# A change to a kernel

A Trainium2 kernel in Tile. Each change is traced through the code before it is run; then its result is given, and at the end why.

## The inputs

The reference program's inputs, by name, type and shape:

~~~text
x: float32 [6250, 128]
src: int32 [100000]
dst: int32 [100000]
edge_type_32: int32 [100000]
node_type_16: int32 [6250]
L0_gnn_Wk: float32 [2, 16, 128, 128]
L0_gnn_Wq: float32 [2, 16, 128, 128]
L0_gnn_Wv: float32 [2, 16, 128, 128]
L0_gnn_Wa: float32 [2, 16, 128, 128]
L0_gnn_Watt: float32 [2, 8, 32, 16, 16]
L0_gnn_Wmsg: float32 [2, 8, 32, 16, 16]
L0_gnn_pri: float32 [2, 8, 32]
L0_gnn_skip: float32 [2, 16]
L0_gnn_ln_g: float32 [2, 128]
L0_gnn_ln_b: float32 [2, 128]
L0_gnn_ff_w: float32 [128, 128]
L0_gnn_ff_b: float32 [128]
~~~

## The kernel

This version passes the check below. Parts that the changes do not touch are left out, as marked.

~~~python
import itertools
from contextlib import ExitStack
import concourse.bass as bass
import concourse.tile as tile
from concourse import mybir
from concourse.bass import ds
from concourse.masks import make_identity
from concourse._compat import with_exitstack
# ... lines 9 to 14 stand in the diff
PSUM = bass.MemoryType.PSUM
DRAM = bass.MemoryType.DRAM
P = 128
J = 17
BIG = 1.0e30
LN_EPS = 1e-5
SB = 4
NC = 4
BINS = P // NC
# ... lines 24 to 63 left out
):
    nc = tc.nc
    N, D = out.shape
    NP = x.shape[0]
    NT = NP // P
    EC = src.shape[1]
    NCH = EC // J
    L, TY, _, _ = Wk.shape
    _, H, RT, HS, _ = Watt.shape
    HP = H // 2
    TG = RT // 16
    TC = TY // NC
    LOW = bins_of_degrees(P * EC / N)
# ... lines 77 to 83 left out
    KO = [sum(GB[:b]) for b in range(NB)]
# ... lines 85 to 88 left out
    PAD = P * EC + P
    STB0 = 4
    NEAR = 64
    assert D == P and H * HS == D and H == 8 and HS == 16 and EC % J == 0 and NP > N and L == 2
    assert max(KB) * H + P <= 512 and max(KB) <= P and min(KB) >= CH and NR >= NP and NB <= P and TY == NC * TC
    WIN = SB * P
    LO, HI = windows_of_types(N, NP - N, TY, WIN)
    WC = max(HI[t] - LO[t] for t in range(TY)) + WIN
# ... lines 97 to 100 left out
    tabs = [dram.tile([NP * RT, 2 * D], F32, name=f"tab{l}") for l in range(L)]
# ... lines 102 to 122 left out
    wkqv = wts.tile([P, 3, TY, D], F32, name="wkqv")
    wq0 = wts.tile([P, TY, D], F32, name="wq0")
    wa = wts.tile([P, TY, D], F32, name="wa")
    bdk = wts.tile([P, RT, 2 * HS], F32, name="bdk")
    bdv = wts.tile([P, RT, 2 * HS], F32, name="bdv")
    prit = wts.tile([P, RT], F32, name="prit")
# ... lines 129 to 135 left out
    def load_edge_weights(l):
        nc.vector.memset(bdk, 0.0)
        nc.vector.memset(bdv, 0.0)
        for h in range(H):
            s = slice(h * HS, (h + 1) * HS)
            c = slice((h % 2) * HS, (h % 2 + 1) * HS)
# ... lines 142 to 144 left out
            (nc.scalar if l else nc.sync).dma_start(prit[s, :],
                                                    pri[l, h:h + 1, :].to_broadcast([HS, RT]))
    def scale_edge_weights():
        first = nc.vector.tensor_scalar(prit, prit, 1.0 / float(HS) ** 0.5, None, op0=ALU.mult)
        nc.vector.tensor_tensor(bdk, bdk, prit.unsqueeze(2).to_broadcast([P, RT, 2 * HS]),
                                op=ALU.mult)
        return first
# ... lines 152 to 192 left out
    on = On()
    def rows(ap, i0, k):
        return ap[i0 * P:(i0 + k) * P, :].rearrange("(i p) d -> p i d", p=P)
    def masked(pool, types, ntb, hT, n):
        for t in types:
            xm = pool.tile([P, SB * P], F32, name="xm", bufs=TC)
            on.vector.scalar_tensor_tensor(xm[:, :n], ntb[:, :n], float(t), hT[:, :n],
                                           op0=ALU.is_equal, op1=ALU.mult)
# ... lines 201 to 206 left out
        some = 2 if len(types) > TC else TC
# ... lines 208 to 221 left out
    def table_block(pool, ps_pool, kT, vT, i, share, bufs, store, w=1):
        for tg in range(TG):
            tt = slice(tg * 16, (tg + 1) * 16)
            st = pool.tile([P, 16, 2 * D], F32, name="st", bufs=bufs)
            for half, (yT, bd) in enumerate(((kT, bdk), (vT, bdv))):
                for hp in range(0, HP, w):
                    pt = ps_pool.tile([P, w, SB * P], F32, name="tb").rearrange(
                        "p b (t c) -> p b t c", t=16)
                    for b in range(w):
                        s = slice((hp + b) * 2 * HS, (hp + b + 1) * 2 * HS)
# ... lines 232 to 234 left out
                    c0 = half * D + hp * 2 * HS
                    to = st[:, :, c0:c0 + w * 2 * HS].rearrange("p t (b c) -> p b t c", b=w)
                    if hp in share:
                        nc.vector.tensor_copy(to, pt)
                    else:
                        stream[nc.scalar] = nc.scalar.copy(to, pt)
                yield
            store(tg, st)
    prep = ctx.enter_context(ExitStack())
    pp = prep.enter_context(tc.tile_pool(name="prep", bufs=1))
    pp2 = prep.enter_context(tc.tile_pool(name="prep2", bufs=2))
    pps = prep.enter_context(tc.tile_pool(name="prep_ps", bufs=1, space=PSUM))
    dsti = pp.tile([P, EC], I32, name="dsti")
    srci = pp.tile([P, EC], I32, name="srci")
    eti = pp.tile([P, EC], I32, name="eti")
    kvi = pp.tile([P, EC], I32, name="kvi")
    nxt = pp.tile([P, 1], I32, name="nxt")
    nti = pp.tile([P, NT], I32, name="nti")
    ntr = pp.tile([NT, P], I32, name="ntr")
    nc.sync.dma_start(ntr, ntype.rearrange("(i p) -> i p", p=P))
    nc.sync.dma_start(dsti, dst[0:P])
    nc.sync.dma_start(nxt, dst[1:P + 1, 0:1])
    nc.sync.dma_start(srci, src)
    nc.sync.dma_start(eti, etype)
# ... lines 259 to 265 left out
    colf = pp.tile([P, P], F32, name="colf")
    rowf = pp.tile([P, 1], F32, name="rowf")
    nc.gpsimd.iota(colf, pattern=[[1, P]], base=0, channel_multiplier=0,
                   allow_small_or_imprecise_dtypes=True)
    nc.gpsimd.iota(rowf, pattern=[[0, 1]], base=0, channel_multiplier=1,
# ... lines 271 to 275 left out
    tp = prep.enter_context(tc.tile_pool(name="tp", bufs=2))
    tnb = prep.enter_context(tc.tile_pool(name="tnb", bufs=7, space=PSUM))
    base_t = pp.tile([P, 2, TY], F32, name="base_t")
    for t in range(TY):
        nc.gpsimd.memset(base_t[:, 0, t:t + 1], float(LO[t]))
        nc.gpsimd.memset(base_t[:, 1, t:t + 1], float(HI[t] - LO[t]))
    caps = pp.tile([P, BINS], F32, name="caps")
    rooms = [P * sum(1 for k in OWN_SLOTS if j == BINS - 1 or k >= LOW + BINS - 1 - j)
             for j in range(BINS)]
# ... lines 285 to 290 stand in the diff
    nc.vector.tensor_copy(ntrf, ntr)
    nt_ps = pps.tile([P, NT], F32, name="ps")
    nc.tensor.transpose(nt_ps, ntrf, ident[:NT, :NT])
    above = pp.tile([P, P], F32, name="above")
    nc.vector.tensor_scalar(above, colf, rowf, None, op0=ALU.is_gt)
    above_b = pp.tile([P, P], BF16, name="above_b")
    nc.vector.tensor_copy(above_b, above)
    upto_b = pp.tile([P, P], BF16, name="upto_b")
# ... lines 299 to 301 left out
    ntf = pp.tile([P, NT], F32, name="ntf")
    nc.vector.tensor_copy(ntf, nt_ps)
    ty1 = tp.tile([P, TY, NT], BF16, name="ty1", tag="st", bufs=STB0)
    nc.vector.tensor_tensor(ty1, ntf.unsqueeze(1).to_broadcast([P, TY, NT]),
                            colf[:, :TY].unsqueeze(2).to_broadcast([P, TY, NT]), op=ALU.is_equal)
    ty1f = ty1.rearrange("p t i -> p (t i)")
    sums_t = tp.tile([P, 4, wide], F32, name="sums_t", tag="st", bufs=STB0)
    cnt_t, run_t, at_t, got_t = (sums_t[:, i] for i in range(4))
    ones = pp.tile([P, P], F32, name="ones")
    nc.vector.memset(ones, 1.0)
    colb = pp.tile([P, P], BF16, name="colb")
    nc.vector.tensor_copy(colb, colf)
    below = pp.tile([P, P], F32, name="below")
    nc.vector.tensor_scalar(below, colf, rowf, None, op0=ALU.is_lt)
    c_pss = [tnb.tile([P, SB * P], F32, name="tb") for _ in range(2)]
    b_pss = [tnb.tile([P, SB * P], F32, name="tb") for _ in range(2)]
    for m, pss in ((ones_b, c_pss), (upto_b, b_pss)):
        for h, ps in enumerate(pss):
# ... lines 320 to 326 stand in the diff
        nc.vector.tensor_tensor(at_t[:, h * half:(h + 1) * half],
                                run_t[:, h * half:(h + 1) * half], b_pss[h][:, :half], op=ALU.add)
    nc.vector.tensor_tensor(got_t, at_t, ty1f, op=ALU.mult)
    place = pp.tile([P, NT], F32, name="place")
    nc.vector.tensor_reduce(place, got_t.rearrange("p (t i) -> p i t", t=TY), axis=AX.X, op=ALU.add)
    placei = pp.tile([P, NT], I32, name="placei")
    nc.vector.tensor_copy(placei, place)
# ... lines 334 to 360 stand in the diff
    nc.vector.scalar_tensor_tensor(inv, inv2[:, 0], float(P), inv2[:, 1], op0=ALU.mult, op1=ALU.add)
    def spans(t):
        end = min(-(-(HI[t] + WIN) // P), NT)
        return LO[t] // P, end, (LO[t + 1] if t + 1 < TY else NT * P) // P
    XB = max(spans(t)[1] - (spans(t - 1)[1] if t else spans(t)[0]) for t in range(TY))
    fetched = []
    def fetch(t):
        old = spans(t - 1)[1] if t else spans(t)[0]
        n = spans(t)[1] - old
        xg = tp.tile([P, XB, D], F32, name="xg", bufs=2) if n else None
        for i in range(n):
            nc.gpsimd.indirect_dma_start(
                out=xg[:, i, :], out_offset=None, in_=x,
                in_offset=bass.IndirectOffsetOnAxis(ap=inv[:, old + i:old + i + 1], axis=0))
        fetched.append(xg)
    fetch(0)
    falls = pp.tile([P, EC], F32, name="falls", tag="lo")
    nc.vector.tensor_tensor(falls[:, :EC - 1], dsti[:, :EC - 1], dsti[:, 1:], op=ALU.is_gt)
    nc.vector.tensor_tensor(falls[:, EC - 1:], dsti[:, EC - 1:], nxt, op=ALU.is_gt)
    nfalls = pp.tile([P, 2], F32, name="nfalls")
    nc.vector.tensor_reduce(nfalls[:, 0:1], falls, axis=AX.X, op=ALU.add)
    lowest = pp.tile([P, 1], F32, name="lowest")
    nc.vector.tensor_copy(lowest, dsti[:, 0:1])
    nc.vector.tensor_scalar(nfalls[:, 1:2], dsti[:, EC - 1:], lowest, None, op0=ALU.subtract)
    nc.vector.tensor_scalar(nfalls[:, 1:2], nfalls[:, 1:2], float(NEAR), None, op0=ALU.is_ge)
    nc.vector.tensor_tensor(nfalls[:, 0:1], nfalls[:, 0:1], nfalls[:, 1:2], op=ALU.max)
    nf_ps = pps.tile([P, 1], F32, name="ps")
    nc.tensor.matmul(nf_ps, ones, nfalls[:, 0:1], start=True, stop=True)
# ... lines 389 to 425 stand in the diff
        nc.sync.dma_start(sk, skip[l:l + 1, :].to_broadcast([P, TY]))
# ... lines 427 to 432 stand in the diff
        tot = pp.tile([P, NT], F32, name="tot")
        yield
        nc.vector.tensor_copy(tot, tot_ps)
        pre_ps = pps.tile([P, NT], F32, name="ps")
        nc.tensor.matmul(pre_ps, above, deg, start=True, stop=True)
        ptr = pp.tile([P, NT], F32, name="ptr")
        yield
        nc.vector.tensor_tensor_scan(ptr, ones[:, :NT], tot, 0.0, op0=ALU.mult, op1=ALU.add)
        nc.vector.tensor_tensor(ptr, ptr, tot, op=ALU.subtract)
# ... lines 442 to 444 left out
    def degrees_any(got):
        loi = pp.tile([P, EC], I32, name="loi", tag="lo")
        hii = pp.tile([P, EC], I32, name="hii", tag="srci")
        lob = pp.tile([P, EC], BF16, name="lob", tag="eti")
        hib = pp.tile([P, EC], BF16, name="hib", tag="onehot")
        nc.vector.tensor_single_scalar(loi, dsti, P - 1, op=ALU.bitwise_and)
        nc.vector.tensor_single_scalar(hii, dsti, 7, op=ALU.arith_shift_right)
# ... lines 452 to 454 left out
        for c in range(NCH):
            cols = slice(c * J, (c + 1) * J)
            ol = tp.tile([P, J, P], BF16, name="ol", tag="st", bufs=STB0)
            oh = tp.tile([P, J, NT], BF16, name="oh", tag="st", bufs=STB0)
            nc.vector.tensor_tensor(ol, lob[:, cols].unsqueeze(2).to_broadcast([P, J, P]),
                                    colb.unsqueeze(1).to_broadcast([P, J, P]), op=ALU.is_equal)
            nc.vector.tensor_tensor(oh, hib[:, cols].unsqueeze(2).to_broadcast([P, J, NT]),
                                    colb[:, :NT].unsqueeze(1).to_broadcast([P, J, NT]),
                                    op=ALU.is_equal)
            for j in range(J):
                nc.tensor.matmul(deg_ps, ol[:, j, :], oh[:, j, :],
                                 start=(c == 0 and j == 0), stop=(c == NCH - 1 and j == J - 1))
# ... lines 467 to 493 stand in the diff
                colf.unsqueeze(1).to_broadcast([P, SB, P]), op=ALU.is_equal)
            oh = pp2.tile([P, SB, NT], BF16, name="oh", tag="rh", bufs=1)
            nc.vector.tensor_tensor(
                oh, at[:, 1, sl].unsqueeze(2).to_broadcast([P, SB, NT]),
                colf[:, :NT].unsqueeze(1).to_broadcast([P, SB, NT]), op=ALU.is_equal)
# ... lines 499 to 505 stand in the diff
            c0, ol, ov = counted.pop(0)
            for c in range(SB):
                for i in range(2):
# ... lines 509 to 526 stand in the diff
        nc.vector.tensor_copy(deg, deg_ps)
        nc.vector.tensor_tensor(deg_far, deg_far, deg, op=ALU.subtract)
        nc.vector.scalar_tensor_tensor(deg, deg_far, far, deg, op0=ALU.mult, op1=ALU.add)
        yield from ordered(got, deg)
    unsorted = nc.values_load(nfi[0:1, 0:1], min_val=0, max_val=P * EC)
    cnt = dram.tile([NP + P, 1], I32, name="cnt")
    order = dram.tile([P * EC, 2], I32, name="order")
    with tc.If(unsorted > 0):
        found = []
        for _ in degrees_any(found):
            pass
        ptr = found[0][1]
# ... lines 539 to 541 left out
        with tc.For_i(0, EC, 1) as j:
            pair = pp.tile([P, 2], I32, name="pair")
            nc.vector.tensor_copy(pair[:, 0:1], dsti[:, ds(j, 1)])
            nc.vector.tensor_copy(pair[:, 1:2], kvi[:, ds(j, 1)])
            df = pp.tile([P, 1], F32, name="df")
            nc.vector.tensor_copy(df, pair[:, 0:1])
            c0 = pp.tile([P, 1], I32, name="c0")
            nc.gpsimd.indirect_dma_start(
                out=c0, out_offset=None, in_=cnt[:],
                in_offset=bass.IndirectOffsetOnAxis(ap=pair[:, 0:1], axis=0))
            dr_ps = pps.tile([P, P], F32, name="ps")
            nc.tensor.transpose(dr_ps, df.to_broadcast([P, P]), ident)
            same = pp.tile([P, P], F32, name="same")
            nc.vector.tensor_scalar(same, dr_ps, df, None, op0=ALU.is_equal)
            prior = pp.tile([P, P], F32, name="prior")
            nc.vector.tensor_tensor(prior, same, below, op=ALU.mult)
            n_same = pp.tile([P, 1], F32, name="n_same")
            nc.vector.tensor_reduce(n_same, same, axis=AX.X, op=ALU.add)
            n_prior = pp.tile([P, 1], F32, name="n_prior")
            nc.vector.tensor_reduce(n_prior, prior, axis=AX.X, op=ALU.add)
            c0f = pp.tile([P, 1], F32, name="c0f")
            nc.vector.tensor_copy(c0f, c0)
# ... lines 564 to 568 left out
            nc.vector.tensor_scalar(last, n_prior, 1.0, n_same, op0=ALU.add, op1=ALU.is_equal)
            spare = pp.tile([P, 1], F32, name="spare")
            nc.vector.tensor_scalar(spare, rowf, float(NP), None, op0=ALU.add)
            nc.vector.tensor_tensor(df, df, spare, op=ALU.subtract)
# ... lines 573 to 575 left out
            nc.gpsimd.indirect_dma_start(
                out=cnt[:], out_offset=bass.IndirectOffsetOnAxis(ap=to[:, 0:1], axis=0),
                in_=c1, in_offset=None)
            nc.gpsimd.indirect_dma_start(
                out=order[:], out_offset=bass.IndirectOffsetOnAxis(ap=pos[:, 0:1], axis=0),
                in_=pair, in_offset=None)
        both = tp.tile([P, EC, 2], I32, name="both", tag="st", bufs=STB0)
        nc.sync.dma_start(both, order.rearrange("(p j) c -> p j c", p=P))
        nc.vector.tensor_copy(dsti, both[:, :, 0])
        nc.vector.tensor_copy(kvi, both[:, :, 1])
    nc.sync.dma_start(kvs[:P * EC, 0].rearrange("(p j) -> p j", p=P), kvi)
    nc.sync.dma_start(kvs[P * EC:, :], zrow)
    for r in range(N * RT, NP * RT, P):
        n = min(P, NP * RT - r)
        nc.sync.dma_start(tabs[1][r:r + n, :], zeros[:n])
    with tc.manual_schedule(engines={mybir.EngineType.Pool, *engines}):
        def rank_order():
            found = []
            yield from degrees(found)
            deg, ptr = found[0]
            real = pp.tile([P, NT], F32, name="real")
            nc.vector.tensor_scalar(real, nodef, float(N), None, op0=ALU.is_lt)
            nc.vector.tensor_tensor(deg, deg, real, op=ALU.mult)
            clsi = pp.tile([P, NT], I32, name="clsi")
            nc.vector.tensor_single_scalar(clsi, nti, TC.bit_length() - 1,
                                           op=ALU.arith_shift_right)
            key = pp.tile([P, NT], F32, name="key")
            nc.vector.tensor_scalar(key, deg, float(LOW), 0.0, op0=ALU.subtract, op1=ALU.max)
            nc.vector.tensor_scalar(key, key, float(BINS - 1), float(BINS - 1),
                                    op0=ALU.min, op1=ALU.subtract)
            nc.vector.scalar_tensor_tensor(key, clsi, float(BINS), key,
                                           op0=ALU.mult, op1=ALU.subtract)
            none = pp.tile([P, NT], F32, name="none")
            nc.vector.tensor_scalar(none, real, -1.0, -float(NR + P), op0=ALU.add, op1=ALU.mult)
            nc.vector.tensor_tensor(key, key, none, op=ALU.add)
            def keys_of(i0, k):
                oc = pp2.tile([P, SB, P], BF16, name="keys", tag="oc")
                nc.vector.tensor_tensor(
                    oc[:, :k], key[:, i0:i0 + k].unsqueeze(2).to_broadcast([P, k, P]),
                    colf.unsqueeze(1).to_broadcast([P, k, P]), op=ALU.is_equal)
# ... lines 616 to 627 left out
            sums = pp.tile([P, 4, P], F32, name="keysums")
            many, upto, placed, limits = (sums[:, i] for i in range(4))
            def classes(of):
                return of.rearrange("p (c j) -> p c j", c=NC)
# ... lines 632 to 637 left out
            nc.vector.tensor_tensor(classes(placed)[:, :, 1:], classes(upto)[:, :, 1:],
                                    classes(upto)[:, :, :BINS - 1], op=ALU.subtract)
            nc.vector.scalar_tensor_tensor(limits, cls, float(CB * P), upto,
# ... lines 641 to 644 left out
            parti = pp2.tile([P, 2, P], I32, name="parti", tag="rl", bufs=1)
            nc.vector.tensor_single_scalar(parti[:, 0], placedi, P - 1, op=ALU.bitwise_and)
            nc.vector.tensor_tensor(parti[:, 1], placedi, parti[:, 0], op=ALU.subtract)
            minus = pp.tile([P, P], BF16, name="minus")
            nc.vector.tensor_scalar(minus, parti[:, 0], is_row[:, 0:1], None, op0=ALU.mult)
            nc.vector.scalar_tensor_tensor(minus, parti[:, 1], is_row[:, 1:2], minus,
# ... lines 651 to 653 left out
            nc.vector.tensor_tensor(past.rearrange("p j c -> p c j"), classes(many),
                                    classes(placed), op=ALU.subtract)
# ... lines 656 to 658 left out
            nc.vector.tensor_scalar(full, upto[:, P - 1:P], float(MB * P), None, op0=ALU.is_gt)
# ... lines 660 to 662 left out
            nc.vector.tensor_tensor(pastf, upto, pastf, op=ALU.subtract)
            shifts = placed
            nc.vector.scalar_tensor_tensor(classes(shifts), past.rearrange("p j c -> p c j"),
                                           float(MIXED0), classes(limits),
                                           op0=ALU.add, op1=ALU.subtract)
# ... lines 668 to 672 left out
            for i0, k in superblocks(NT):
# ... lines 674 to 685 left out
                nc.vector.tensor_reduce(here, oc[:, :k].rearrange("p k c -> p c k"), axis=AX.X,
                                        op=ALU.add)
                was, seen = seen, pp2.tile([P, P], BF16, name="seen")
# ... lines 689 to 692 left out
                for got, what in ((move, shifts), (room, limits)):
                    to = pp2.tile([P, SB, P], F32, name="rl", bufs=1)
                    nc.vector.tensor_tensor(to[:, :k], oc[:, :k],
                                            what.unsqueeze(1).to_broadcast([P, k, P]), op=ALU.mult)
                    nc.vector.tensor_reduce(got[:, i0:i0 + k], to[:, :k], axis=AX.X, op=ALU.add)
                    yield
                to = pp2.tile([P, SB, P], F32, name="rl", bufs=1)
                nc.vector.tensor_tensor(to[:, :k], oc[:, :k], c_ps[:, :k], op=ALU.mult)
                nc.vector.tensor_reduce(rank[:, i0:i0 + k], to[:, :k], axis=AX.X, op=ALU.add)
# ... lines 702 to 705 left out
            nc.vector.tensor_tensor(rank, rank, nodef, op=ALU.subtract)
# ... lines 707 to 711 left out
            nc.vector.tensor_single_scalar(parts[:, 0], ranki, P - 1, op=ALU.bitwise_and)
# ... lines 713 to 717 left out
            for c, what in enumerate((ptr, deg, nti)):
# ... lines 719 to 721 left out
            for i0, k in superblocks(NT):
                sl = slice(i0, i0 + k)
                ol = pp2.tile([P, SB, P], F32, name="rl", bufs=1)
                nc.vector.tensor_tensor(
                    ol[:, :k], partf[:, 0, sl].unsqueeze(2).to_broadcast([P, k, P]),
                    colf.unsqueeze(1).to_broadcast([P, k, P]), op=ALU.is_equal)
                oh = pp2.tile([P, SB, NB], F32, name="rh", bufs=1)
                nc.vector.tensor_tensor(
                    oh[:, :k], partf[:, 1, sl].unsqueeze(2).to_broadcast([P, k, NB]),
                    colf[:, :NB].unsqueeze(1).to_broadcast([P, k, NB]), op=ALU.is_equal)
                ov = pp2.tile([P, SB, 4, NB], F32, name="rv", bufs=1)
                nc.vector.tensor_tensor(
                    ov[:, :k], oh[:, :k].unsqueeze(2).to_broadcast([P, k, 4, NB]),
                    say[:, sl].unsqueeze(3).to_broadcast([P, k, 4, NB]), op=ALU.mult)
# ... lines 736 to 744 left out
            nc.vector.tensor_scalar(nonempty, degr, 0.0, None, op0=ALU.is_gt)
            gap = pp.tile([P, NB], F32, name="gap")
            nc.vector.tensor_scalar(gap, meta[:, 0], 0.0, float(NP + 1),
                                    op0=ALU.is_equal, op1=ALU.mult)
            nc.vector.tensor_tensor(meta[:, 0], meta[:, 0], gap, op=ALU.add)
            nc.vector.tensor_scalar(node, meta[:, 0], -1.0, None, op0=ALU.add)
            for tg in range(TG):
                nc.vector.tensor_scalar(row2[:, tg], meta[:, 0], float(TG), float(tg - TG),
                                        op0=ALU.mult, op1=ALU.add)
            some = pp.tile([P, NB], I32, name="some")
            nc.vector.tensor_scalar(some, meta[:, 0], -1.0, float(NP - 1),
# ... lines 756 to 762 left out
            yield "gathers"
            rest_at = []
            beside = limits_of(meta, full, rest_at)
            stored = []
            for i0, k in superblocks(NB):
                for b in range(i0, i0 + k):
                    nc.gpsimd.indirect_dma_start(
                        out=ell[:, KO[b]:KO[b] + (OWN if b == TOP else KB[b])], out_offset=None,
                        in_=kvs[:],
                        in_offset=bass.IndirectOffsetOnAxis(ap=start[:, b:b + 1], axis=0))
                    nc.vector.tensor_scalar(neg[:, NO[b]:NO[b] + KB[b]], colf[:, :KB[b]],
# ... lines 774 to 782 stand in the diff
                        out=xr[:, i, :], out_offset=None, in_=x,
                        in_offset=bass.IndirectOffsetOnAxis(ap=some[:, i0 + i:i0 + i + 1], axis=0))
                    if i % 2 or i == k - 1:
                        next(beside, None)
                        yield "gathers"
                stored.append((rows(xrd, i0, k), xr[:, :k]))
                if i0 <= TOP < i0 + k:
                    for _ in beside:
                        pass
# ... lines 792 to 798 stand in the diff
            nc.vector.tensor_scalar(past[:, 0:1], degr[:, TOP:TOP + 1], float(OWN), 0.0,
                                    op0=ALU.subtract, op1=ALU.max)
            many = pp.tile([P, 1], I32, name="many_rows")
            nc.vector.tensor_scalar(many, past[:, 0:1], float(REST - 1), None, op0=ALU.add)
            nc.vector.tensor_single_scalar(many, many, REST.bit_length() - 1,
                                           op=ALU.arith_shift_right)
            nc.vector.tensor_copy(past[:, 1:2], many)
            row_ps = pps.tile([P, 2], F32, name="ps")
# ... lines 807 to 809 left out
            ends = pp.tile([P, 2], F32, name="row_ends")
            nc.vector.tensor_copy(ends[:, 0:1], row_ps[:, 0:1])
            nc.vector.tensor_tensor(ends[:, 1:2], ends[:, 0:1], past[:, 1:2], op=ALU.add)
            crowd = pp.tile([P, 1], F32, name="crowd")
            nc.vector.tensor_scalar(crowd, row_ps[:, 1:2], float(P), None, op0=ALU.is_gt)
            nc.vector.tensor_scalar(rows_of, colf, ends[:, 0:1], None, op0=ALU.is_ge)
            nc.vector.scalar_tensor_tensor(rows_of, colf, ends[:, 1:2], rows_of,
                                           op0=ALU.is_lt, op1=ALU.mult)
            say = pp.tile([P, 2], F32, name="say_rows")
            nc.vector.tensor_scalar(say[:, 0:1], ends[:, 0:1], -float(REST), float(OWN),
                                    op0=ALU.mult, op1=ALU.add)
            nc.vector.tensor_tensor(say[:, 0:1], say[:, 0:1], meta[:, 1, TOP:TOP + 1], op=ALU.add)
            nc.vector.tensor_copy(say[:, 1:2], ends[:, 0:1])
# ... lines 823 to 830 left out
            at = pp.tile([P, 1], I32, name="rest_at")
            nc.vector.scalar_tensor_tensor(at, rowf, float(REST), got[:, 0:1],
                                           op0=ALU.mult, op1=ALU.add)
            rest_at.append(at)
            nc.vector.tensor_tensor(got[:, 1:2], rowf, got[:, 1:2], op=ALU.subtract)
            nc.vector.tensor_scalar(nth, colf[:, :RK], got[:, 1:2], None, op0=ALU.is_equal)
            yield
            onehot = pp.tile([P, NB, TY], F32, name="onehot")
            nc.vector.tensor_tensor(onehot, meta[:, 3].unsqueeze(2).to_broadcast([P, NB, TY]),
                                    colf[:, :TY].unsqueeze(1).to_broadcast([P, NB, TY]),
                                    op=ALU.is_equal)
            for l in range(L):
                sk = sks[l]
                oa = pp.tile([P, NB, TY], F32, name="oa", tag="srci")
                nc.vector.tensor_tensor(oa, onehot, sk.unsqueeze(1).to_broadcast([P, NB, TY]),
                                        op=ALU.mult)
                nc.vector.tensor_reduce(alpha[:, l], oa, axis=AX.X, op=ALU.add)
# ... lines 848 to 852 left out
            for b in range(NB):
                nc.vector.memset(room[:, b:b + 1], float(KB[b]))
# ... lines 855 to 857 left out
            nc.vector.tensor_tensor(room, degr, room, op=ALU.is_gt)
            nc.vector.tensor_reduce(two[:, 0:1], room, axis=AX.X, op=ALU.max)
            nc.vector.tensor_tensor(two[:, 0:1], two[:, 0:1], full, op=ALU.max)
            nc.vector.tensor_tensor(two[:, 0:1], two[:, 0:1], crowd, op=ALU.max)
            nc.vector.tensor_reduce(two[:, 1:2], degr, axis=AX.X, op=ALU.max)
# ... lines 863 to 866 left out
            nc.vector.tensor_reduce(most, two_ps, axis=AX.X, op=ALU.max)
# ... lines 868 to 870 left out
            nc.vector.tensor_tensor(over, mt_ps[:, 0:1], odd[0:1, :], op=ALU.max)
# ... lines 872 to 874 left out
        held = {}
        def first0(got):
            n = spans(0)[1]
            assert HI[0] == 0 and HI[1] <= WIN == n * P
            xg = fetched.pop(0)
            hT, kT, vT = (tp.tile([P, w], F32, name=name)
# ... lines 881 to 883 left out
            for i0, k in ((0, 1), (1, n - 1)):
                sl = slice(i0 * P, (i0 + k) * P)
                tr = tnb.tile([P, SB * P], F32, name="tb")
                for i in range(k):
                    nc.tensor.transpose(tr[:, i * P:(i + 1) * P], xg[:, i0 + i, :], ident)
                nc.scalar.copy(hT[:, sl], tr[:, :k * P])
                if i0:
                    yield
                for i, (yT, copy) in enumerate(((kT, nc.scalar.copy), (vT, nc.vector.tensor_copy))):
                    ps = tnb.tile([P, SB * P], F32, name="tb")
                    nc.tensor.matmul(ps[:, :k * P], wkqv[:, i, 0, :], hT[:, sl], start=True, stop=True)
                    put = copy(yT[:, sl], ps[:, :k * P])
# ... lines 896 to 901 stand in the diff
            n = b1 - old
            xg = fetched.pop(0)
            at = nc.values_load(shift_t[0:1, t:t + 1], engines=engines, min_val=0,
                                max_val=HI[t] - LO[t],
                                skip_runtime_bounds_check_because="held between 0 and the most")
            yield
            hT, kT, vT = (tp.tile([P, w], F32, name=name)
                          for name, w in (("hT", WB * P), ("kT", WC), ("vT", WC)))
            if t + 1 < TY and HI[t + 1] - LO[t] > WIN:
                for yT in (kT, vT):
                    nc.gpsimd.memset(yT[:, WIN:HI[t + 1] - LO[t]], 0.0)
            was = spans(t - 1)[0] * P
            for to, of, end in ((hT, held[0], old * P), (kT, held[1], HI[t]),
                                (vT, held[2], HI[t])):
                nc.vector.tensor_copy(to[:, :end - LO[t]], of[:, LO[t] - was:end - was])
            yield
            for i0 in range(0, n, SB):
                k = min(SB, n - i0)
                tr = tnb.tile([P, SB * P], F32, name="tb")
                for i in range(k):
                    nc.tensor.transpose(tr[:, i * P:(i + 1) * P], xg[:, i0 + i, :], ident)
                c0 = (old - b0 + i0) * P
                nc.scalar.copy(hT[:, c0:c0 + k * P], tr[:, :k * P])
                yield
            if b1 == NT and (b1 - b0) * P < HI[t] - LO[t] + WIN:
                nc.vector.memset(hT[:, (b1 - b0) * P:], 0.0)
            for i, yT in enumerate((kT, vT)):
                ps = tnb.tile([P, SB * P], F32, name="tb")
                nc.tensor.matmul(ps, wkqv[:, i, t, :], hT[:, ds(at, WIN)], start=True, stop=True)
                yield
                if i:
                    nc.vector.tensor_copy(yT[:, ds(at, WIN)], ps)
                else:
                    nc.scalar.copy(yT[:, ds(at, WIN)], ps)
# ... lines 936 to 941 left out
        def put0(st, tg, b):
            put = nc.gpsimd.indirect_dma_start(
                out=tabs[0].rearrange("(n t) c -> n (t c)", t=16),
                out_offset=bass.IndirectOffsetOnAxis(ap=rows1[:, tg, b:b + 1], axis=0),
                in_=st.rearrange("p t c -> p (t c)"), in_offset=None,
                bounds_check=NP * TG - 1, oob_is_err=False)
            for other in tables0:
                tc.declare_no_dep(put.ins, other.ins, reason="rows of other nodes")
# ... lines 950 to 954 left out
        for t in range(TY):
            b0, _, b1 = spans(t)
            beside = linears0(got, t + 1) if t + 1 < TY else iter(())
            if not t:
                beside = itertools.chain(first, beside)
            if t + 2 < TY:
                fetch(t + 2)
            for b in range(b0, b1):
                def store(tg, st, b=b):
                    put0(st, tg, b)
                share = (1, 3) if b == 0 or stage in ("gathers", "done") else ()
                for half, _ in enumerate(table_block(tp, tnb, *got[t], b - b0, share, STB0, store)):
# ... lines 967 to 974 left out
    def arm(fast):
# ... lines 976 to 981 left out
        ep = ctx2.enter_context(tc.tile_pool(name="ep", bufs=2))
# ... lines 983 to 988 left out
        if fast:
            mixed = [(NC * CB + i0, k, range(TY)) for i0, k in superblocks(MB)]
# ... lines 991 to 998 left out
        else:
            sbs = [(i0, k, range(TY)) for i0, k in superblocks(NB)]
# ... lines 1001 to 1007 left out
        def old_rows(of, i0, k):
            hr = npl.tile([P, SB, D], F32, name="hr", bufs=3 if fast else 1)
            nc.sync.dma_start(hr[:, :k], rows(of, i0, k))
            return hr
        def q_rows(ps, k, q):
            qT = npl.tile([P, SB * P], F32, name="qT", tag="th")
            on.scalar.copy(qT[:, :k * P], ps[:, :k * P])
# ... lines 1015 to 1017 left out
            on.scalar.copy(q, tq[:, :k * P].rearrange("p (i d) -> p i d", i=k))
# ... lines 1019 to 1028 left out
        def queries1(got, i0, k, types):
            hq = ep.tile([P, SB, 2, D], F32, name="hq", tag="st", bufs=STB)
# ... lines 1031 to 1033 left out
        def edges(l):
# ... lines 1035 to 1040 left out
            def tick(n):
# ... lines 1042 to 1046 left out
                for of in (work, pieces):
                    if of:
                        w = of[0]
                        w[2] += w[1] * n
                        while w[2] >= 1.0:
                            w[2] -= 1.0
                            if next(w[0], of) is of:
                                of.pop(0)
                                break
            def rush(of, gen):
                while any(w[0] is gen for w in of):
                    for _ in of.pop(0)[0]:
                        pass
            def leave():
                for r in results:
                    r[0] -= 1
                if results and results[0][0] <= 0:
                    put_out(*results.pop(0)[1])
            def slots(s):
                return sum(GB[b] for b in range(sbs[s][0], sbs[s][0] + sbs[s][1]))
            def query(s, i):
                if l == 0:
                    return got[s][0][:, i, :], None
                pair = tps.tile([P, 2, SB * P], F32, name="tb")
                nc.scalar.copy(pair[:, 1, :D], got[s][0][:, i, :])
                return pair[:, 1, :D], pair
            def moved(pair, by, what, to):
# ... lines 1074 to 1077 left out
                nc.scalar.copy(to, ps)
            def finished(s, i, chunks, kvt, a, pair, sums, den):
# ... lines 1080 to 1093 left out
                on.vector.tensor_reduce(m, av.rearrange("p k h -> p h k"), axis=AX.X, op=ALU.max)
                yield
                on.vector.tensor_tensor(av, av, m.unsqueeze(1).to_broadcast([P, K, H]),
                                        op=ALU.subtract)
# ... lines 1098 to 1107 left out
                on.vector.tensor_reduce(den[:, i, :], w.rearrange("p k h -> p h k"),
                                        axis=AX.X, op=ALU.add)
# ... lines 1110 to 1127 left out
                if rest is not None:
# ... lines 1129 to 1132 left out
                    on.vector.tensor_reduce(wr, wk.rearrange("p r c -> p c r"), axis=AX.X,
# ... lines 1134 to 1143 left out
                on.vector.tensor_reduce(sums[:, i, :], acc.rearrange("p k c -> p c k"),
                                        axis=AX.X, op=ALU.add)
                if rest is not None:
                    on.vector.tensor_tensor(sums[:, i, :], sums[:, i, :], rest[:, 2, :D],
                                            op=ALU.add)
                if i == k - 1:
                    spread(work, nodes(l, *sbs[s], sums, den, *got[s][1:], lambda gen: table(s, gen)),
# ... lines 1151 to 1168 left out
            for s, (i0, k, types) in enumerate(sbs):
# ... lines 1170 to 1174 left out
                sums = ep.tile([P, SB, D], F32, name="sums")
                den = ep.tile([P, SB, H], F32, name="den")
                for i in range(k):
# ... lines 1178 to 1194 left out
                    for j0, j1 in chunks:
# ... lines 1196 to 1198 left out
                        for j in range(j0, j1):
                            at = KO[b] + j
                            get = nc.gpsimd.indirect_dma_start(
                                out=kv[:, j - j0, :], out_offset=None, in_=tabs[l][:],
                                in_offset=bass.IndirectOffsetOnAxis(ap=ell[:, at:at + 1], axis=0))
                            if at % PAUSES == 0:
                                pause = ep.tile([P, PAUSES, 2, SB * H], BF16, name="pause", bufs=1)
                            for half in range(2):
                                nc.gpsimd.memset(pause[:, at % PAUSES, half], 0.0)
                            if l == 1:
                                for put in puts:
                                    tc.add_manual_dep(
# ... lines 1211 to 1213 left out
                                        reason="rows of the table")
# ... lines 1215 to 1219 left out
                        of = kv[:, 2, :D] if rest else q
                        stream[nc.vector] = nc.vector.tensor_tensor(
                            kk, kk, of.unsqueeze(1).to_broadcast([P, c, D]), op=ALU.mult)
# ... lines 1223 to 1226 left out
                        nc.vector.tensor_reduce(to, kk.rearrange("p k (h d) -> p k h d", h=H),
                                                axis=AX.X, op=ALU.add)
# ... lines 1229 to 1243 left out
                    before = finished(s, i, chunks, kvt, a, pair, sums, den)
# ... lines 1245 to 1247 left out
            while results:
                put_out(*results.pop(0)[1])
            while work or pieces or late:
                if late and not pieces:
                    later()
                for of in (work, pieces, pieces, pieces):
                    if of and next(of[0][0], of) is of:
                        of.pop(0)
            while results:
                put_out(*results.pop(0)[1])
# ... lines 1258 to 1272 left out
        def rstd_of(mv, k):
# ... lines 1274 to 1278 left out
            on.scalar.activation(rs[:, :k], rs[:, :k], AF.Exp, scale=-0.5)
# ... lines 1280 to 1297 left out
        def nodes(l, i0, k, types, sums, den, ntb, hr, table):
# ... lines 1299 to 1301 left out
            hag = yield from normalized(sums, den, i0, k)
# ... lines 1303 to 1309 left out
            on.scalar.activation(th[:, :n], y[:, :n], AF.Tanh, scale=0.5)
            hb = npl.tile([P, SB, D], F32, name="hb")
            for i in range(k):
                on.scalar.activation(hb[:, i, :], hr[:, i, :], AF.Copy,
                                     scale=beta[:, l, i0 + i:i0 + i + 1])
# ... lines 1315 to 1330 left out
            for i in range(k):
                on.vector.scalar_tensor_tensor(hs[:, i, :], hs[:, i, :], mv[:, i, 0:1], gt[:, l],
                                               op0=ALU.subtract, op1=ALU.mult)
# ... lines 1334 to 1342 left out
            if not last:
                if fast and i0 == sbs[0][0]:
                    scale_edge_weights()
                if fast and len(types) > TC:
                    h2 = npl.tile([P, SB * P], F32, name="h2", tag="hb")
                    on.scalar.copy(h2[:, :n], hT[:, :n])
# ... lines 1349 to 1351 left out
                    for js in ((0, 1), (2,)):
                        outs += [nps.tile([P, SB * P], F32, name="nb") for _ in js]
                        for t0 in range(0, TY, 2):
                            xms = list(masked(npl, types[t0:t0 + 2], ntb, h2, n))
                            yield
                            for t, xm in xms:
                                for j in js:
                                    on.tensor.matmul(outs[j][:, :n], wkqv[:, j, t, :], xm[:, :n],
                                                     start=(t == 0), stop=(t == TY - 1))
# ... lines 1361 to 1455 left out
        def edges_any(l):
            with tc.tile_pool(name="sp", bufs=1) as sp:
# ... lines 1458 to 1476 left out
                with tc.For_i(0, rounds, 1):
                    for b in range(NB):
# ... lines 1479 to 1492 left out
                        nc.vector.tensor_reduce(a, kv[:, :D].rearrange("p (h d) -> p h d", h=H),
                                                axis=AX.X, op=ALU.add)
# ... lines 1495 to 1599 left out
~~~

## The check

Each version is built for the chip and then run in the instruction-level simulator with its race detector on. The run must end, and the outputs must be finite and agree with the reference within bounds. A version can fail by a data race, a semaphore race, a deadlock, NaN or inf, wrong values, a read of memory that it has not written, or a refusal by the build. The simulator fills memory that was never written with NaN and refuses most reads of bytes that still belong to an earlier tile. Tile gives a tile its slot at its first write; tiles of one tag take their slots in the order in which the code first writes them, while other ready work may be reordered; a deadlock over slots is found when the kernel is built.

## Change 1, to the kernel above

~~~diff
--- before.py
+++ after.py
@@ -9,6 +9,7 @@
 F32 = mybir.dt.float32
 BF16 = mybir.dt.bfloat16
 I32 = mybir.dt.int32
+U32 = mybir.dt.uint32
 AF = mybir.ActivationFunctionType
 ALU = mybir.AluOpType
 AX = mybir.AxisListType
@@ -285,6 +286,12 @@
     for j in range(BINS):
         if j == 0 or rooms[j] != rooms[j - 1]:
             nc.gpsimd.memset(caps[:, j:], float(rooms[j]))
+    deg_far = pp.tile([P, NT], F32, name="deg_far")
+    nc.gpsimd.memset(deg_far, 0.0)
+    zrow = pp.tile([P, 1], I32, name="zrow")
+    nc.gpsimd.memset(zrow, 0)
+    zeros = pp.tile([P, 2 * D], F32, name="zeros")
+    nc.gpsimd.memset(zeros, 0.0)
     wide = TY * NT
     half = wide // 2
     ntrf = pp.tile([NT, P], F32, name="ntrf")
@@ -320,7 +327,7 @@
             nc.tensor.matmul(ps[:, :half], m, ty1f[:, h * half:(h + 1) * half],
                              start=True, stop=True)
     nc.vector.tensor_copy(cnt_t[:, :half], c_pss[0][:, :half])
-    nc.scalar.copy(cnt_t[:, half:], c_pss[1][:, :half])
+    nc.vector.tensor_copy(cnt_t[:, half:], c_pss[1][:, :half])
     nc.vector.tensor_tensor_scan(run_t, ones[:, 0:1].to_broadcast([P, wide]), cnt_t, 0.0,
                                  op0=ALU.mult, op1=ALU.add)
     for h in range(2):
@@ -334,27 +341,24 @@
     placep = pp.tile([P, 2, NT], I32, name="placep")
     nc.vector.tensor_single_scalar(placep[:, 1], placei, 7, op=ALU.arith_shift_right)
     nc.vector.tensor_single_scalar(placep[:, 0], placei, P - 1, op=ALU.bitwise_and)
-    placeb = pp.tile([P, 2, NT], BF16, name="placeb")
-    nc.vector.tensor_copy(placeb, placep)
+    placeb = pp.tile([P, NT], BF16, name="placeb")
+    nc.vector.tensor_copy(placeb, placep[:, 1])
+    placef = pp.tile([P, NT], F32, name="placef")
+    nc.vector.tensor_copy(placef, placep[:, 0])
     row1 = tp.tile([P, NT, P], BF16, name="row1", tag="st", bufs=STB0)
-    col1 = tp.tile([P, NT, 3, NT], BF16, name="col1", tag="st", bufs=STB0)
+    col1 = tp.tile([P, NT, 2, NT], BF16, name="col1", tag="st", bufs=STB0)
     inv_ps = pps.tile([P, 2, NT], F32, name="ps")
-    sort_cuts = [slice(0, 17), slice(17, 34), slice(34, NT)]
-    for sl in sort_cuts:
+    for i0 in range(0, NT, 17):
+        sl = slice(i0, min(i0 + 17, NT))
         k = sl.stop - sl.start
-        nc.vector.tensor_tensor(col1[:, sl, 2], placeb[:, 1, sl].unsqueeze(2).to_broadcast([P, k, NT]),
+        nc.vector.tensor_tensor(col1[:, sl, 1], placeb[:, sl].unsqueeze(2).to_broadcast([P, k, NT]),
                                 colb[:, :NT].unsqueeze(1).to_broadcast([P, k, NT]), op=ALU.is_equal)
-        nc.gpsimd.tensor_tensor(col1[:, sl, 0], col1[:, sl, 2],
+        nc.vector.tensor_tensor(col1[:, sl, 0], col1[:, sl, 1],
                                 colb[:, sl].unsqueeze(2).to_broadcast([P, k, NT]), op=ALU.mult)
-        nc.scalar.activation(col1[:, sl, 1], col1[:, sl, 2], AF.Copy, scale=rowf)
-    for i0, i1 in ((0, 17), (17, 34), (34, 43), (43, NT)):
-        sl, k = slice(i0, i1), i1 - i0
-        nc.vector.tensor_tensor(
-            row1[:, sl], placeb[:, 0, sl].unsqueeze(2).to_broadcast([P, k, P]),
-            colb.unsqueeze(1).to_broadcast([P, k, P]), op=ALU.is_equal)
-        for i in range(i0, i1):
-            nc.tensor.matmul(inv_ps, row1[:, i], col1[:, i, 0:2], start=(i == 0), stop=(i == NT - 1))
-    nc.vector.scalar_tensor_tensor(kvi, srci, float(RT), eti, op0=ALU.mult, op1=ALU.add)
+        nc.vector.tensor_scalar(col1[:, sl, 1], col1[:, sl, 1], rowf, None, op0=ALU.mult)
+        for i in range(sl.start, sl.stop):
+            nc.vector.tensor_scalar(row1[:, i], colb, placef[:, i:i + 1], None, op0=ALU.is_equal)
+            nc.tensor.matmul(inv_ps, row1[:, i], col1[:, i], start=(i == 0), stop=(i == NT - 1))
     inv2 = pp.tile([P, 2, NT], F32, name="inv2")
     nc.vector.tensor_copy(inv2, inv_ps)
     inv = pp.tile([P, NT], I32, name="inv")
@@ -389,37 +393,12 @@
     rows1 = pp.tile([P, TG, NT], I32, name="rows1")
     for tg in range(TG):
         nc.vector.tensor_scalar(rows1[:, tg], inv, float(TG), float(tg), op0=ALU.mult, op1=ALU.add)
+    nc.vector.scalar_tensor_tensor(kvi, srci, float(RT), eti, op0=ALU.mult, op1=ALU.add)
+    scale_edge_weights()
     nfi = pp.tile([1, 1], I32, name="nfi")
     nc.vector.tensor_copy(nfi, nf_ps[0:1, :])
     far = pp.tile([P, 1], F32, name="far")
-    nc.vector.tensor_scalar(far, nf_ps, 1.0, None, op0=ALU.min)
-    scale_edge_weights()
-    first_t = pp.tile([P, 2, TY], F32, name="first_t")
-    firsts = [of.rearrange("p (t i) -> p t i", t=TY)[:, :, 0] for of in (run_t, cnt_t)]
-    nc.vector.tensor_tensor(first_t[:, 0], firsts[0], firsts[1], op=ALU.subtract)
-    nc.vector.tensor_tensor(first_t[:, 0], first_t[:, 0], base_t[:, 0], op=ALU.subtract)
-    nc.vector.tensor_scalar(first_t[:, 1], first_t[:, 0], 0.0, None, op0=ALU.max)
-    nc.vector.tensor_tensor(first_t[:, 1], first_t[:, 1], base_t[:, 1], op=ALU.min)
-    shift_t = pp.tile([P, TY], I32, name="shift_t")
-    nc.vector.tensor_copy(shift_t, first_t[:, 1])
-    odd_t = pp.tile([P, 2, TY], F32, name="odd_t")
-    nc.vector.tensor_tensor(odd_t[:, 0], first_t[:, 0], first_t[:, 1], op=ALU.not_equal)
-    nc.vector.tensor_reduce(odd_t[:, 1], cnt_t.rearrange("p (t i) -> p t i", t=TY),
-                            axis=AX.X, op=ALU.add)
-    nc.vector.tensor_scalar(odd_t[:, 1], odd_t[:, 1], float(WIN), None, op0=ALU.is_gt)
-    odd = pp.tile([P, 1], F32, name="odd")
-    nc.vector.tensor_reduce(odd, odd_t.rearrange("p a t -> p (a t)"), axis=AX.X, op=ALU.max)
-    nc.vector.tensor_copy(nti, ntf)
-    is_row = pp.tile([P, 2], F32, name="is_row")
-    for i in range(2):
-        nc.vector.tensor_scalar(is_row[:, i:i + 1], rowf, float(i), -1.0, op0=ALU.is_equal,
-                                op1=ALU.mult)
-    deg_far = pp.tile([P, NT], F32, name="deg_far")
-    nc.vector.memset(deg_far, 0.0)
-    zrow = pp.tile([P, 1], I32, name="zrow")
-    nc.vector.memset(zrow, 0)
-    zeros = pp.tile([P, 2 * D], F32, name="zeros")
-    prepared = nc.vector.memset(zeros, 0.0)
+    prepared = nc.vector.tensor_scalar(far, nf_ps, 1.0, None, op0=ALU.min)
     sks = []
     for l in range(L):
         sk = pp2.tile([P, TY], F32, name="sk")
@@ -427,6 +406,27 @@
         nc.scalar.activation(sk, sk, AF.Sigmoid)
         sks.append(sk)
     prep_order.close()
+    first_t = pp.tile([P, 2, TY], F32, name="first_t")
+    shift_t = pp.tile([P, TY], I32, name="shift_t")
+    odd = pp.tile([P, 1], F32, name="odd")
+    is_row = pp.tile([P, 2], F32, name="is_row")
+    def settled():
+        firsts = [of.rearrange("p (t i) -> p t i", t=TY)[:, :, 0] for of in (run_t, cnt_t)]
+        nc.vector.tensor_tensor(first_t[:, 0], firsts[0], firsts[1], op=ALU.subtract)
+        nc.vector.tensor_tensor(first_t[:, 0], first_t[:, 0], base_t[:, 0], op=ALU.subtract)
+        nc.vector.tensor_scalar(first_t[:, 1], first_t[:, 0], 0.0, None, op0=ALU.max)
+        nc.vector.tensor_tensor(first_t[:, 1], first_t[:, 1], base_t[:, 1], op=ALU.min)
+        nc.vector.tensor_copy(shift_t, first_t[:, 1])
+        odd_t = pp.tile([P, 2, TY], F32, name="odd_t")
+        nc.vector.tensor_tensor(odd_t[:, 0], first_t[:, 0], first_t[:, 1], op=ALU.not_equal)
+        nc.vector.tensor_reduce(odd_t[:, 1], cnt_t.rearrange("p (t i) -> p t i", t=TY),
+                                axis=AX.X, op=ALU.add)
+        nc.vector.tensor_scalar(odd_t[:, 1], odd_t[:, 1], float(WIN), None, op0=ALU.is_gt)
+        nc.vector.tensor_reduce(odd, odd_t.rearrange("p a t -> p (a t)"), axis=AX.X, op=ALU.max)
+        nc.vector.tensor_copy(nti, ntf)
+        for i in range(2):
+            nc.vector.tensor_scalar(is_row[:, i:i + 1], rowf, float(i), -1.0, op0=ALU.is_equal,
+                                    op1=ALU.mult)
     def ordered(got, deg):
         tot_ps = pps.tile([P, NT], F32, name="ps")
         nc.tensor.matmul(tot_ps, ones, deg, start=True, stop=True)
@@ -467,27 +467,38 @@
         nc.vector.tensor_copy(deg_far, deg_ps)
         yield from ordered(got, deg_far)
     def degrees(got):
-        rel = pp.tile([P, EC], F32, name="rel", tag="lo")
-        nc.vector.tensor_scalar(rel, dsti, lowest, None, op0=ALU.subtract)
+        rel = pp.tile([P, EC + NEAR], F32, name="rel", tag="lo")
+        nc.vector.tensor_scalar(rel[:, :EC], dsti, lowest, None, op0=ALU.subtract)
+        nc.vector.tensor_scalar(rel[:, EC:], colf[:, :NEAR], -1.0, float(NEAR - 1),
+                                op0=ALU.mult, op1=ALU.add)
         nid = pp.tile([P, NEAR], I32, name="nid")
-        nc.vector.tensor_scalar(nid, colf[:, :NEAR], lowest, None, op0=ALU.add)
+        nc.vector.tensor_scalar(nid, rel[:, EC:], lowest, None, op0=ALU.add)
         parts = pp.tile([P, 2, NEAR], I32, name="nidparts")
         nc.vector.tensor_single_scalar(parts[:, 0], nid, P - 1, op=ALU.bitwise_and)
         nc.vector.tensor_single_scalar(parts[:, 1], nid, 7, op=ALU.arith_shift_right)
-        at = pp.tile([P, 2, NEAR], F32, name="nidat")
+        sums = pp.tile([P, EC], F32, name="sums", tag="eti")
+        near, ends = sums[:, :NEAR], sums[:, NEAR:2 * NEAR + 1]
+        at = sums[:, 3 * NEAR:5 * NEAR].rearrange("p (a c) -> p a c", a=2)
         nc.vector.tensor_copy(at, parts)
         yield
-        near = pp.tile([P, NEAR], F32, name="near")
-        same = pp.tile([P, EC], BF16, name="same_dst", tag="eti")
+        found = pp.tile([P, NEAR], U32, name="found")
+        for c0 in range(0, NEAR, 8):
+            nc.vector.max_index(found[:, c0:c0 + 8], rel[:, EC + c0:EC + c0 + 8], rel)
+            if c0 % 16:
+                yield
+        nc.vector.tensor_copy(near, found)
+        nc.vector.memset(ends[:, 0:1], float(EC))
+        nc.vector.tensor_tensor_scan(ends[:, 1:], near, near, float(EC), op0=ALU.min, op1=ALU.min)
+        whole = pp.tile([P, NEAR], I32, name="whole")
+        nc.vector.tensor_tensor(whole, ends[:, :NEAR], ends[:, 1:], op=ALU.subtract)
+        part = pp.tile([P, 2, NEAR], I32, name="part")
+        nc.vector.tensor_single_scalar(part[:, 0], whole, P - 1, op=ALU.bitwise_and)
+        nc.vector.tensor_tensor(part[:, 1], whole, part[:, 0], op=ALU.subtract)
+        yield
         deg_ps = pps.tile([P, NT], F32, name="ps")
         counted = []
         def counts(c0):
             sl = slice(c0, c0 + SB)
-            whole = pp2.tile([P, SB], I32, name="whole")
-            nc.vector.tensor_copy(whole, near[:, sl])
-            part = pp2.tile([P, 2, SB], I32, name="part")
-            nc.vector.tensor_single_scalar(part[:, 0], whole, P - 1, op=ALU.bitwise_and)
-            nc.vector.tensor_tensor(part[:, 1], whole, part[:, 0], op=ALU.subtract)
             ol = pp2.tile([P, SB, P], BF16, name="ol", tag="oc")
             nc.vector.tensor_tensor(
                 ol, at[:, 0, sl].unsqueeze(2).to_broadcast([P, SB, P]),
@@ -499,7 +510,7 @@
             ov = pp2.tile([P, 2, SB, NT], BF16, name="ov", tag="ovb")
             for i in range(2):
                 nc.vector.tensor_tensor(ov[:, i], oh,
-                                        part[:, i].unsqueeze(2).to_broadcast([P, SB, NT]),
+                                        part[:, i, sl].unsqueeze(2).to_broadcast([P, SB, NT]),
                                         op=ALU.mult)
             counted.append((c0, ol, ov))
         def summed():
@@ -509,18 +520,10 @@
                     nc.tensor.matmul(deg_ps, ol[:, c], ov[:, i, c], start=(c0 + c + i == 0),
                                      stop=(c0 + c == NEAR - 1 and i == 1))
         for c0 in range(0, NEAR, SB):
-            for c in range(c0, c0 + SB):
-                nc.vector.tensor_scalar(same, rel, float(c), None, op0=ALU.is_equal, op1=ALU.add,
-                                        accum_out=near[:, c:c + 1])
-                if c % 2:
-                    yield
             if counted:
                 summed()
-            if c0 % 8:
-                yield
             counts(c0)
             yield
-        yield
         summed()
         yield
         deg = pp.tile([P, NT], F32, name="deg")
@@ -774,9 +777,9 @@
                                             degr[:, b:b + 1], -BIG, op0=ALU.is_ge, op1=ALU.mult)
                     if (b - i0) % 2 or b == i0 + k - 1:
                         next(beside, None)
-                        yield "gathers"
+                    yield "gathers"
                 if stored:
-                    nc.gpsimd.dma_start(*stored.pop())
+                    nc.sync.dma_start(*stored.pop())
                 xr = tp.tile([P, SB, D], F32, name="xr")
                 for i in range(k):
                     nc.gpsimd.indirect_dma_start(
@@ -792,7 +795,7 @@
                     nc.gpsimd.indirect_dma_start(
                         out=ell[:, KO[TOP] + OWN:KO[TOP] + OWN + REST], out_offset=None, in_=kvs[:],
                         in_offset=bass.IndirectOffsetOnAxis(ap=rest_at[0][:, 0:1], axis=0))
-            nc.gpsimd.dma_start(*stored.pop())
+            nc.sync.dma_start(*stored.pop())
             yield "done"
         def limits_of(meta, full, rest_at):
             past = pp.tile([P, 2], F32, name="past_own")
@@ -896,6 +899,7 @@
                     if i and not i0:
                         behind(put, prepared)
                 yield
+            settled()
         def linears0(got, t):
             b0, b1, _ = spans(t)
             old = spans(t - 1)[1]
~~~

### Trace

1. The diff, hunk by hunk.
- Header: the alias `U32` is added.
- Prep: `deg_far`, `zrow` and `zeros` get Pool memsets, earlier than before.
- Type counts: the second half of `cnt_t` is copied from `c_pss[1]` by Vector, not Scalar.
- Inverse sort: `placeb` shrinks to [P, NT]; `placef` is new; `col1` has two planes instead of three; `row1` is written one block at a time; the matmul into `inv_ps` takes `col1[:, i]`.
- Before the If: `kvi` and `scale_edge_weights()` move; `prepared` is now the write of `far`.
- `settled()` takes over `first_t`, `shift_t`, `odd`, `nti`, `is_row`; it runs at the end of `first0`.
- `degrees`: 64 counting passes become eight `max_index` calls, a scan and differences. Tag "lo" grows by 64 columns, and `sums` takes tag "eti".
- Gathers: one more kind of yield, and the `xrd` stores go from Pool to SP.

2. Inverse sort. Is each plane of `col1` right after the in-place scaling? Plane 1 is first the one-hot of the block. Plane 0 is `col1[:, sl, 1]` times `colb[:, sl]`, the source block number, and is written before `nc.vector.tensor_scalar(col1[:, sl, 1], col1[:, sl, 1], rowf, ...)` turns plane 1 into the source partition. Tile orders that write after that read. Values up to 127 are exact in BF16. For i = 0, 17 and NT-1, `row1[:, i]` compares `colb` with the FP32 scalar `placef[:, i:i+1]`, so the product puts block and partition into `inv_ps[:, 0]` and `inv_ps[:, 1]`. The next line forms `inv2[:, 0] * P + inv2[:, 1]`, which matches.

3. The accumulation into `inv_ps`: `start=(i == 0)` and `stop=(i == NT - 1)` occur once each. Slices of 17 cover 0 to NT, with the last cut by `min`. The output is 2·NT FP32 words, the same shape as before.

4. Prep fills. `deg_far` is written by Pool, overwritten inside the If, and read in `degrees` afterwards; all are SBUF, which Pool can reach. `zrow` and `zeros` are read by DMAs below their memsets, and Tile supplies the waits. The Vector copy of `c_pss[1]` has one PSUM input, which the Trainium skill allows.

5. `kvi` now comes after the inverse sort. Does a later tile of tags "srci" or "eti" overwrite its inputs first? `hii` and `lob` are first written inside the If, below `kvi`. The first reader of `kvi` is also there, or the store to `kvs`. Closed by that order.

6. Who writes what `settled()` used to supply? `linears0` reads `shift_t` in `values_load`. For t = 0 the code has `beside = itertools.chain(first, beside)`, so the generator of type 1 starts its body only after `first` ends, and `settled()` is the last statement of `first0`. That closes `shift_t`.

7. `nti` and `is_row` are read by `rank_order` after `degrees`. Printed yields before `clsi`: one after `at`, four in the `max_index` loop (c0 = 8, 24, 40, 56), one after `part`, sixteen in the counting loop, one after the last `summed()`, then at least two in `ordered`: about 25. `first0` shows three: one for i0 = 0 and two for i0 = 1. The lines that step the two generators (967 to 974) are left out, so the interleaving is not proved, but a wide margin is visible. `odd` is read later still, in the limits part.

8. `run_t` and `cnt_t` are views of `sums_t`, tag "st" with `bufs=STB0`, 4 slots. Its last reader moves behind the If. Could a slot deadlock follow? `ty1`, `sums_t`, `row1`, `col1` take four slots. `ty1` is done after `got_t` and the count matmuls, `row1` and `col1` after the last `inv_ps` matmul, so three slots become free without `settled()`. The If needs two per trip (`ol`, `oh`), then one for `both`. Slots come from a free pool, not by strict rotation, so `oh` does not have to have the slot of `sums_t`.

9. The table tiles `st` also want that tag. Each is freed by its scatter `put0`, which comes after that tile's copies and does not depend on `settled()`. Three slots keep circulating until `sums_t` is released, so nothing circular shows.

10. `degrees`, tail values: `rel[:, EC + c]` is 63 - c, running from 63 to 0. Does `max_index` always find a match? The searched `rel` includes its own tail, so value 63 - c occurs at least at EC + c. The values of each eight are distinct and descending. Input and values are FP32, the result is U32: legal shapes (eight values, eight indices), all SBUF.

11. Scan: `ends[:, 0]` is EC, and `ends[:, c + 1]` is the minimum of EC and `near[0..c]`. In an ascending row that is the first place with a value of at least 63 - c. Then `ends[c] - ends[c + 1]` is the count of value 63 - c. Check with a row 0, 0, 2 (EC = 3): for c = 61 (value 2) the index is 2, giving 3 - 2 = 1; for c = 62 (value 1) the index is in the tail, so 0; for c = 63 the index is 0, giving 2. Correct.

12. Node numbers: `nid` is `rel[:, EC:]` plus `lowest`, so column c names `lowest + 63 - c`, the same reversal as `whole`. Rows outside the assumptions (a fall, or a span of 64 or more) set `nfalls`; then `far` is 1 and `deg_far - deg` plus `deg` restores the exact sum. The wrong `deg` stays finite, since a match always exists.

13. Columns inside `sums`: `near` 0..63, `ends` 64..128, `at` 192..319. All three are written before being read and do not overlap. It needs EC of at least 320; EC's value is not printed. `part[:, 0]` is at most 127 and `part[:, 1]` a multiple of 128, exact in the BF16 `ov`.

14. PSUM group `deg_ps`: start when c0 + c + i is 0, stop at column 63 with i = 1. `counts(c0)` follows `summed()` of the earlier block; the last `summed()` after the loop closes the group.

15. SP stores: `xr` has two slots; its gathers precede the store, and the store of block group s is issued before `xr` of group s + 1 is allocated. Group s + 2 waits for that store only. The DRAM readers of `xrd` on SP get Tile's wait. Net SBUF growth is a few hundred bytes, and `col1` shrinks; a total cannot be formed.

16. Weighing: no certain fault appears. The riskiest new access is the late read of `sums_t` in tag "st", closed by three other slots whose holders end early; next is the read of `nti`, closed by the yield counts as far as printed. The forecast is that the version passes, with slot deadlock as the leading residual.

Verdict before the run: it passes the check (chance of passing: 77 in 100).

### Result

The version deadlocked.

~~~text
DeadlockException: Deadlock detected!
Tile ol_452 (needed by I-442, BassTileConditionalBlock from kernel.py::537) is waiting for a slot of tag 'st' of pool 'tp' (bufs=4); only 1 of that tag's slots is held (by sums_t_234), but this control-flow block can't start until as many are free as its body uses.
Tile tb_1568 (needed by I-1569, InstMatmult from kernel.py::233) is waiting for a slot of tag 'tb' (without tag= or offset=, a tile's tag is its name) of pool 'tnb' (bufs=7); all of that tag's slots are held by tb_1545, tb_1548, tb_1551, tb_1554, tb_1557, tb_1562, tb_1565.
If the tiles on a line above must be live at the same time, raise bufs= for their tag or give some of them another tag.
  line 1600, in kernel: with tile.TileContext(nc) as tc:
~~~

## Trying a fix

The message's first line says that the conditional block at line 537 needs tag 'st' of pool 'tp' with more of its 4 slots free than the three left, and that sums_t_234 holds the other. That block is `with tc.If(unsorted > 0)`, whose body writes `ol`, `oh` and `both`. The change moved the last reads of `run_t` and `cnt_t`, both views of `sums_t`, into `settled()`, which `first0` calls behind the If. So the block waits for a release that follows it. The second line, seven 'tb' tiles held in `tnb` while tb_1568 waits, is likely a consequence: table matmuls ahead, copies stopped behind the block. A repair must finish the three reads of `sums_t` above the If. Moving only those keeps the rest deferred and takes no extra SBUF, unlike a separate tag.

~~~diff
--- before.py
+++ after.py
@@ -399,4 +399,10 @@
     nc.vector.tensor_copy(nfi, nf_ps[0:1, :])
     far = pp.tile([P, 1], F32, name="far")
+    first_t = pp.tile([P, 2, TY], F32, name="first_t")
+    firsts = [of.rearrange("p (t i) -> p t i", t=TY)[:, :, 0] for of in (run_t, cnt_t)]
+    nc.vector.tensor_tensor(first_t[:, 0], firsts[0], firsts[1], op=ALU.subtract)
+    odd_t = pp.tile([P, 2, TY], F32, name="odd_t")
+    nc.vector.tensor_reduce(odd_t[:, 1], cnt_t.rearrange("p (t i) -> p t i", t=TY),
+                            axis=AX.X, op=ALU.add)
     prepared = nc.vector.tensor_scalar(far, nf_ps, 1.0, None, op0=ALU.min)
     sks = []
@@ -407,19 +413,13 @@
         sks.append(sk)
     prep_order.close()
-    first_t = pp.tile([P, 2, TY], F32, name="first_t")
     shift_t = pp.tile([P, TY], I32, name="shift_t")
     odd = pp.tile([P, 1], F32, name="odd")
     is_row = pp.tile([P, 2], F32, name="is_row")
     def settled():
-        firsts = [of.rearrange("p (t i) -> p t i", t=TY)[:, :, 0] for of in (run_t, cnt_t)]
-        nc.vector.tensor_tensor(first_t[:, 0], firsts[0], firsts[1], op=ALU.subtract)
         nc.vector.tensor_tensor(first_t[:, 0], first_t[:, 0], base_t[:, 0], op=ALU.subtract)
         nc.vector.tensor_scalar(first_t[:, 1], first_t[:, 0], 0.0, None, op0=ALU.max)
         nc.vector.tensor_tensor(first_t[:, 1], first_t[:, 1], base_t[:, 1], op=ALU.min)
         nc.vector.tensor_copy(shift_t, first_t[:, 1])
-        odd_t = pp.tile([P, 2, TY], F32, name="odd_t")
         nc.vector.tensor_tensor(odd_t[:, 0], first_t[:, 0], first_t[:, 1], op=ALU.not_equal)
-        nc.vector.tensor_reduce(odd_t[:, 1], cnt_t.rearrange("p (t i) -> p t i", t=TY),
-                                axis=AX.X, op=ALU.add)
         nc.vector.tensor_scalar(odd_t[:, 1], odd_t[:, 1], float(WIN), None, op0=ALU.is_gt)
         nc.vector.tensor_reduce(odd, odd_t.rearrange("p a t -> p (a t)"), axis=AX.X, op=ALU.max)
~~~

With the difference and the reduction above the If, `sums_t` has no later reader, so all 4 'st' slots can be free for the block. `first_t` and `odd_t` are untagged tiles of `pp` that existed already, so no space is added, and the values stay the same. The remaining risk is a second fault hidden by the build failure: the 'tb' wait being independent, or the simulator rejecting `max_index` or the new interleaving. These weigh less than the closed wait. Chance of passing: 84 in 100.

The patched version passed the check.

The pass confirms that the 'st' wait is gone with the three reads above the If, and that the `tb` wait did not outlive it; its mechanism stays a guess. Neither the two moved instructions alone nor any hunk was tested separately, and the patched version was not run on a chip. The patch cures the fault. It gives up deferring two Vector instructions. The try's "must" is too strong: a separate tag would also keep `sums_t` out of the block's slots, but it takes more SBUF, and the total is not printed.

## Why change 1 failed

The rule comes from the message: a control-flow block starts only when as many slots of a tag are free as its whole body uses. Before the change every reader of `run_t` and `cnt_t` stood above the If, so the slot was free in time. Likely, `settled()` could not overtake the block because Vector's set order holds table copies of block 0 first, whose `st` tiles take their slots of tag "st" after the tiles that the If writes.

On a chip. The build stops while the instructions are being ordered, so no program exists and nothing reaches a chip.

The trace in hindsight. Step 8 found the right tile and tag and closed it wrongly: "The If needs two per trip (`ol`, `oh`), then one for `both`", so `oh` "does not have to have the slot of `sums_t`". It assumed that the block draws slots as its trips run. An If is scheduled as one discrete unit, so its demand must be free at its start. `sums` is sliced to column 320, so EC is at least 320 and NCH at least 19: the body writes 39 or more tiles of the tag, and evidently asks for all four slots.

Step 9's "nothing circular shows" repeats the error: it follows the circulating slots and never asks what must finish before the If begins. Its claim that the scatters do not depend on `settled()` fails from type 1 on by the data alone: `linears0` places `kT` and `vT` by `shift_t`, which `settled()` writes, and the table tiles are made from them. Step 16 rests on both, though it named slot deadlock as the residual. Step 1's "one more kind of yield" is also inexact: `yield "gathers"` was dedented, so it now comes for every block. The counts in steps 7, 11 and 13 hold.

To carry over. When a change moves the last read of a tile past a Tile If or another control-flow block, compare the tag's free slots at the start of the block with the slots of that tag that the whole body uses (here evidently all four, however many tiles pass through them), not with one trip's need.
